# A change to a kernel

A Trainium2 kernel in raw Bass. Each change is traced through the code before it is run; then its result is given, and at the end why.

## The inputs

From the reference program:

~~~python
kernel_name = 'mk_xattn_seq_d2_seqx_r2_c85a3e'
~~~

The reference program's inputs, by name, type and shape:

~~~text
x: float32 [4, 2048, 512]
ctx_1024: float32 [4, 154, 512]
mask_BxS2_bf1: bool [4, 154]
L0_xattn_Wq: float32 [512, 512]
L0_xattn_Wk: float32 [512, 512]
L0_xattn_Wv: float32 [512, 512]
L0_xattn_Wo: float32 [512, 512]
L0_xattn_g_q: float32 [512]
L0_xattn_g_c: float32 [512]
L0_xattn_g_out: float32 [512]
L1_xattn_W_q: float32 [512, 128]
L1_xattn_W_k: float32 [512, 128]
L1_xattn_W_v: float32 [512, 128]
L1_xattn_W_o: float32 [128, 512]
L1_xattn_w1: float32 [512, 512]
L1_xattn_b1: float32 [512]
L1_xattn_w2: float32 [512, 512]
L1_xattn_b2: float32 [512]
~~~

## The kernel

This version passes the check below. Parts that the changes do not touch are left out, as marked.

~~~python
from contextlib import ExitStack
import concourse.bass as bass
from concourse import mybir
F32 = mybir.dt.float32
F16 = mybir.dt.float16
U8 = mybir.dt.uint8
ALU = mybir.AluOpType
ACT = mybir.ActivationFunctionType
AX = mybir.AxisListType
P = 128
D = 512
C = D // P
B, S, SK = 4, 2048, 154
KM = 128
KP = 32
REST = SK - KP
PAD = KM - REST
T = 512
SUB = T // P
NT = B * S // T
TPB = S // T
H0, D0 = 16, 32
H1, D1 = 8, 16
G0 = H0 // 4
G1 = H1 // 4
EPS = 1e-6
WS = 64.0
UNIT = 2 * SK
K0_BLK, K0_ST, K0_V, K0_VR = G0 * 4 * SK, H0 * SK, 2 * (D + 4 * 32 + 32), 2 * 4 * D0
IMG0 = K0_BLK + K0_ST + K0_V + K0_VR
K1_ST, K1_BLK, K1_V, K1_VR = H1 * SK, H1 * SK, 2 * H1 * 32, 2 * G1 * 32
IMG1 = K1_ST + K1_BLK + K1_V + K1_VR
VAL = K0_V // 2
class Steps:
    def __init__(self, names):
        self.names = names.split() if isinstance(names, str) else list(names)
        assert len(set(self.names)) == len(self.names)
        self.at = {n: i + 1 for i, n in enumerate(self.names)}
    def upto(self, turn, name):
        return turn * len(self.names) + self.at[name]
def nums(fmt, n):
    return [fmt.format(i) for i in range(n)]
def order_qm():
    return ["q0", "q1"] + [n for m in range(2, G0) for n in nums("m{}", 8 * m - 8)[8 * m - 16:] + [f"q{m}"]] \
        + nums("m{}", 32)[16:]
def order_scores():
    names = nums("r{}", 4) + nums("s0{}", 4)
    for g in range(G0 - 1):
        n = g + 1
        names += [f"s{n}0", f"s{n}1", f"w{g}", f"s{n}2", f"s{n}3", f"v{g}"]
    return names + [f"w{G0 - 1}", f"v{G0 - 1}"]
WEIGHTS = ("wk", "wv", "wq", "wo", "w1", "w2")
SMALLS = ("small_k", "small_v", "small_q", "small_o")
def by_chunks(*names):
# ... lines 55 to 61 stand in the diff
    return [f"kt{m}", f"ks{m}", f"km{m}", f"kb{m}"]
# ... lines 63 to 69 stand in the diff
              + ["ql0", "ql1"] + nums("mx{}", 8) + ["ql2"] + nums("mx{}", 16)[8:] + ["ql3"] + nums("mx{}", 32)[16:])
POOL_F = Steps(["r"] + nums("xl{}", C))
PE_A = Steps(order_scores() + nums("y{}", SUB))
ACT_A = Steps(nums("er{}", 4) + [n for g in range(G0) for n in nums(f"e{g}" + "{}", 4)]
              + nums("oh{}", G0) + nums("sqy{}", SUB))
DVE_A = Steps(nums("o{}", G0) + ["dt", "dg", "rc"] + "rb0 on0 rb1 on1 rb2 on2 rb3 on3".split()
              + nums("y{}", SUB))
POOL_A = Steps(nums("ol{}", G0))
PE_B = Steps(nums("x2t{}", SUB) + ["q"] + nums("m{}", 16) + ["mt"]
             + [n for g in range(G1) for n in [f"r{g}"] + nums(f"s{g}" + "{}", 4) + [f"v{g}"]]
             + nums("xo{}", C) + nums("h{}", C) + nums("f{}", C))
ACT_B = Steps([n for s in range(SUB) for n in (f"xf{s}", f"x2h{s}")] + ["qh", "negm"] + [n for g in range(G1) for n in [f"er{g}"] + nums(f"e{g}" + "{}", 4)]
              + ["oh"] + nums("xh{}", C) + nums("h{}", C))
DVE_B = Steps("ms0 ms1 x2_0 ms2 x2_1 x2l0 ms3 x2_2 x2l1 x2_3 x2l2 x2l3".split() + ["ql"] + nums("mx{}", 16) + ["od0", "rc0", "on0", "od1", "rc1", "on1", "ot", "ol"]
              + ["xo0", "xo1", "xl0", "xo2", "xl1", "xo3", "xl2", "xl3"]
              + [n for f in range(C) for n in (f"hh{f}", f"hl{f}")] + nums("f{}", C))
POOL_B = Steps(nums("ry{}", SUB) + nums("xb{}", C))
def in_turn(units, banks):
    return [(u, banks[i % len(banks)]) for i, u in enumerate(units)]
RING_F = in_turn(PE_F.names, (0, 1))
READER_F = {"xb": ("dve", f"xn{C - 1}"), **{f"q{m}": ("dve", f"ql{m}") for m in range(G0)},
            **{f"m{n}": ("dve", f"mx{n}") for n in range(32)}, "mt": ("act", "negm")}
RING_A = in_turn([n for n in PE_A.names if n[0] not in "wv"], (0, 1))
READER_A = {**{f"s{g}{j}": ("act", f"e{g}{j}") for g in range(G0) for j in range(4)},
            **{f"r{q}": ("act", f"er{q}") for q in range(4)}, **{f"y{s}": ("dve", f"y{s}") for s in range(SUB)}}
RING_B = in_turn(nums("x2t{}", SUB) + ["q"] + nums("m{}", 16) + ["mt"] + [n for g in range(G1) for n in [f"r{g}"] + nums(f"s{g}" + "{}", 4)] \
    + nums("xo{}", C) + nums("h{}", C) + nums("f{}", C), (0, 1))
READER_B = {**{f"x2t{s}": ("dve", f"x2l{s}") for s in range(SUB)}, "q": ("dve", "ql"), **{f"m{n}": ("dve", f"mx{n}") for n in range(16)}, "mt": ("act", "negm"),
            **{f"s{g}{j}": ("act", f"e{g}{j}") for g in range(G1) for j in range(4)},
            **{f"r{g}": ("act", f"er{g}") for g in range(G1)}, **{f"xo{m}": ("dve", f"xo{m}") for m in range(C)},
            **{f"h{f}": ("act", f"h{f}") for f in range(C)}, **{f"f{m}": ("dve", f"f{m}") for m in range(C)}}
QS0 = D0 ** -0.5 / WS
QS1 = D1 ** -0.5 / WS
def bank_before(ring, unit):
    same = [u for u, bank in ring if bank == dict(ring)[unit]]
    k = same.index(unit)
    return (same[k - 1], 0) if k else (same[-1], 1)
def bank_f(unit):
    return dict(RING_F)[unit]
def bank_a(unit):
    return dict(RING_A)[unit]
def bank_b(unit):
    return dict(RING_B)[unit]
def static_first(t):
    return isinstance(t, int) and t == 0
def early(t):
    return isinstance(t, int) and t < 2
def static_last(t):
    return isinstance(t, int) and t == NT - 1
def batch_of(t):
    return t // TPB
def build(nc, x, xt, ctx, ctx_t, mask, mask_t, wq, wk, wv, wo, gq, gc, gout, wq1, wk1, wv1, wo1, w1t, b1, w2t, b2, out):
    stack = ExitStack()
    with stack:
# ... lines 124 to 127 left out
        WQ, WO, W1, W2 = (sb(n, [P, 2, C, D], F16) for n in ("WQ", "WO", "W1", "W2"))
# ... lines 129 to 151 left out
        ybuf = sb("ybuf", [P, SUB, D])
        AT = sb("AT", [P, 2, C, T], F16)
        Qs = sb("Qs", [P, 2, G0, T], F16)
        Qst = sb("Qst", [P, H0, T], F16)
        Pr = sb("Pr", [P, 12, T])
        Ou = ybuf
        AO = sb("AO", [P, 2, C, T], F16)
        DT = sb("DT", [P, 2, T])
        mx = sb("mx", [P, SUB, H0])
        negs = sb("negs", [64, T], F16)
        negm, negm1 = negs[0:H0, :], negs[32:32 + H1, :]
        dq = sb("dq", [P, G0, T // 32])
        rq = sb("rq", [P, G0, T // 32])
        junk = sb("junk", [P, D], F16)
        ss, r1, ssy, ry = (sb(n, [P, SUB]) for n in ("ss", "r1", "ssy", "ry"))
        ms, msy = sb("ms", [P, SUB]), sb("msy", [P, SUB])
        XT = sb("XT", [P, C, T])
        XH = sb("XH", [P, 2, 2, C, T], F16)
        XS, HS = XH[:, 0, :, :, :], XH[:, 1, :, :, :]
        Q1s = sb("Q1s", [P, 2, T], F16)
        Q1st = sb("Q1st", [P, 4, T], F16)
        OD = sb("OD", [P, G1, T])
        rq1 = sb("rq1", [P, G1, T // 32])
        O1s = sb("O1s", [P, 2, T], F16)
        mx1 = sb("mx1", [P, SUB, H1])
        Ht = sb("Ht", [P, 2, T])
        outb = sb("outb", [P, 2, D])
        mrow_u8 = sb("mrow_u8", [P, B * SK], U8)
        mcol_u8, mrem_u8 = (sb(n, [P, B], U8) for n in ("mcol_u8", "mrem_u8"))
        quad, par, sel = sb("quad", [P, 4]), sb("par", [P, 2]), sb("sel", [P, H1])
        inside = sb("inside", [P, 1])
        mcol, mrem, mquad = (sb(n, [P, B]) for n in ("mcol", "mrem", "mquad"))
        cnt, cntv, cntm, cntr = (sb(n, [P, B]) for n in ("cnt", "cntv", "cntm", "cntr"))
        ksum, kmean = sb("ksum", [P, 2, B]), sb("kmean", [P, 2, B])
        ssc, msc, rsc = (sb(n, [P, B + 1]) for n in ("ssc", "msc", "rsc"))
        scl, sclr = sb("scl", [P, B]), sb("sclr", [P, 2])
        junk2 = sb("junk2", [P, D], F16)
        def flat_f32(buf, pattern):
            return buf.bitcast(F32).rearrange(pattern)
        context = flat_f32(AO[:, :, :, :], "p a c t -> p (a c t)").rearrange("p (b d) -> p b d", b=B)
        context_rest = DT[:, 0, :]
        ctx32 = Pr[:, 5:10, :].rearrange("p s t -> p (s t)")[:, 0:C * B * SK].rearrange("p (c n) -> p c n", c=C)
        spare = XH[:, :, :, :, :].rearrange("p x a c t -> p (x a c t)")
        CT = spare[:, 0:2 * C * B * SK].rearrange("p (q c n) -> p q c n", q=2, c=C)
        K1s = spare[:, 2 * C * B * SK:2 * C * B * SK + 4 * B * SK].rearrange("p (b q a k) -> p b q a k", b=B, q=2, a=2)
        CTr = DT[:, 0, :].bitcast(F16).rearrange("p (q c n) -> p q c n", q=2, c=C)
        KT = Pr[:, 0:5, :].bitcast(F16).rearrange("p s t -> p (s t)")[:, 0:2 * G0 * B * SK].rearrange(
            "p (b q m k) -> p b q m k", b=B, q=2, m=G0)
        KF = flat_f32(Qs[:, :, :, :], "p q m t -> p (q m t)")[:, 0:2 * B * SK].rearrange("p (s b k) -> p s b k", s=2, b=B)
        VE = Pr[:, 5:11, :].rearrange("p s t -> p (s t)")[:, 0:B * VAL].rearrange("p (b n) -> p b n", b=B)
        VRs = Pr[:, 11, :]
        V1s = OD[:, :, :].rearrange("p g (x h k) -> p (g x) h k", x=2, h=H1)
# ... lines 204 to 210 stand in the diff
        pairs = [stack.enter_context(nc.psum_tensor(f"pair{i}", [P, 2, T], F32)) for i in range(4)]
        psum = [pair[:, i, :] for pair in pairs for i in range(2)]
        ring_f, ring_a, ring_b, bank_o, bank_d = psum[0:2], psum[2:4], psum[4:6], psum[6], psum[7]
        def dram(name, n, dt):
            return nc.dram_tensor(name, [B * P, n], dt, kind="Internal").ap()
        stacks_d = nc.dram_tensor("stacks_d", [32, B * 2 * H0 * SK], F16, kind="Internal").ap()
        keys_d, keys1_d = dram("keys_d", 2 * G0 * SK, F16), dram("keys1_d", 4 * SK, F16)
        values_d, rest_d = dram("values_d", VAL, F32), dram("rest_d", 4 * D0, F32)
        values1_d, rest1_d = dram("values1_d", H1 * 32, F32), dram("rest1_d", G1 * 32, F32)
        const_ready, weights_in, vec_in = sem("const_ready"), sem("weights_in"), sem("vec_in")
        small_in = {n: sem(f"{n}_in") for n in SMALLS}
        weight_in = {n: sem(f"{n}_in") for n in WEIGHTS}
        weight_g, pool_zero, dve_ones, ones_set = sem("weight_g"), sem("pool_zero"), sem("dve_ones"), sem("ones_set")
        pre_act, pre_pool, pre_pe, pre_dve = (sem(n) for n in ("pre_act", "pre_pool", "pre_pe", "pre_dve"))
        late_in, keys_rest_out = sem("late_in"), sem("keys_rest_out")
        ctx_t_in, ctx_in, mask_in = sem("ctx_t_in"), sem("ctx_in"), sem("mask_in")
        keys_out, stacks_out, keys1_out, values_out, values1_out = (sem(n) for n in ("keys_out", "stacks_out", "keys1_out", "values_out", "values1_out"))
        N_BLK0, N_KEYS0, N_VALUES0, N_IMAGE1 = 16 * 4, 16 * 3, 16 * 2, 16 * 9
        pe_f, act_f, dve_f, pool_f = (sem(n) for n in ("pe_f", "act_f", "dve_f", "pool_f"))
        pe_a, act_a, dve_a, pool_a = (sem(n) for n in ("pe_a", "act_a", "dve_a", "pool_a"))
        pe_b, act_b, dve_b, pool_b = (sem(n) for n in ("pe_b", "act_b", "dve_b", "pool_b"))
        xt_done = sem("xt_done")
        x_in, xres_in, blk0_in, keys0_in, values0_in, kv1_in = (sem(n) for n in ("x_in", "xres_in", "blk0_in", "keys0_in", "values0_in", "kv1_in"))
        stack0_in, stack1_in, max0_in, max1_in = (sem(n) for n in ("stack0_in", "stack1_in", "max0_in", "max1_in"))
        out_done = [sem("out_done0"), sem("out_done1")]
        N_STACK = 12 * 16
        block = stack.enter_context(nc.Block())
        BIG = {"wk": (wk, gc_c, lambda q, c: WKV[:, 0, q, c, :]), "wv": (wv, gc_c, lambda q, c: WKV[:, 1, q, c, :]),
               "wq": (wq, gq_c, lambda q, c: WQ[:, q, c, :]), "wo": (wo, None, lambda q, c: WO[:, q, c, :]),
               "w1": (w1t, None, lambda q, c: W1[:, q, c, :]), "w2": (w2t, None, lambda q, c: W2[:, q, c, :])}
        SMALL = {"small_k": (wk1, lambda q: WKV1[:, 0, q, :, :].rearrange("p c n -> p (c n)")),
                 "small_v": (wv1, lambda q: WKV1[:, 1, q, :, :].rearrange("p c n -> p (c n)")),
                 "small_q": (wq1, lambda q: WQ1[:, q, :, :].rearrange("p c n -> p (c n)")),
                 "small_o": (wo1, lambda q: WO1[:, q, 0, :])}
        @block.sync
        def _(sp):
            def value(v):
                return v if isinstance(v, int) else sp.to_reg(v)
            def load_weight(n):
                sp.dma_start(stage[n][:, :, :], BIG[n][0].rearrange("(c p) n -> p c n", p=P)).then_inc(weight_in[n], 16)
            def load_small(n):
                src = SMALL[n][0].rearrange("(c p) n -> p c n", p=P)
                sp.dma_start(stage_small[n].rearrange("p (c n) -> p c n", c=src.shape[1]), src).then_inc(small_in[n], 16)
            def load_rows(t):
                sp.dma_start(xin[:, :, :], x[bass.ds(t * T, T), :].rearrange("(s p) d -> p s d", p=P)).then_inc(x_in, 16)
            def load_columns(t):
                sp.dma_start(xt_in[:, :, :], xt[bass.ds(t * D, D), :].rearrange("(c p) n -> p c n", p=P)).then_inc(xt_done, 16)
            sp.dma_start(ctx32, ctx_t.rearrange("(c p) n -> p c n", p=P)).then_inc(ctx_t_in, 16)
            load_weight("wk")
            sp.dma_start(context, ctx.rearrange("(b k) d -> k b d", k=SK)[0:KM, :, :]).then_inc(ctx_in, 16)
# ... lines 261 to 263 left out
            load_weight("wq")
# ... lines 265 to 268 left out
            load_small("small_o")
# ... lines 270 to 272 left out
            sp.wait_ge(pre_act, PRE_ACT.upto(0, "wk3"))
            sp.wait_ge(pre_dve, PRE_DVE.upto(0, "wk3"))
            load_weight("wv")
            sp.wait_ge(pre_act, PRE_ACT.upto(0, f"sq{B}"))
            load_weight("wo")
# ... lines 278 to 300 left out
            def store_keys():
                sp.wait_ge(pre_dve, PRE_DVE.upto(0, "kl3"))
# ... lines 303 to 309 left out
            def store_keys1():
                sp.wait_ge(pre_dve, PRE_DVE.upto(0, "k1l1"))
                sp.dma_start(keys1_d.rearrange("(b p) n -> p b n", p=P),
                             K1s.rearrange("p b q a k -> p b (q a k)")).then_inc(keys1_out, 16)
            def store_values1():
                sp.wait_ge(pre_dve, PRE_DVE.upto(0, "v1r"))
# ... lines 316 to 321 left out
            def next_image1(b_):
                if "b" in last_of:
                    sp.wait_ge(pe_b, PE_B.upto(b_, "v1"))
# ... lines 325 to 362 left out
                sp.dma_start(Qst[96:97, :, :], negm).then_inc(max0_in, 16)
            def store(b_, m):
                sp.wait_ge(dve_b, DVE_B.upto(b_, f"f{m}"))
                sp.dma_start(out[bass.ds(b_ * D + m * P, P), :], outb[:, m % 2, :]).then_inc(out_done[m % 2], 16)
            def keep_x(f):
                if not static_first(f):
                    read = value(DVE_A.upto(f - 1, "y3"))
                    sp.wait_ge(dve_a, read)
                sp.dma_start(xres[:, :, :], x[bass.ds(f * T, T), :].rearrange("(s p) d -> p s d", p=P)).then_inc(xres_in, 16)
            def load_x(f):
                if static_last(f):
                    return
                squared = value(ACT_F.upto(f, "sq3"))
                sp.wait_ge(act_f, squared)
                load_rows(f + 1)
            def load_xt(f):
                if static_last(f):
                    return
                hi, lo = value(ACT_F.upto(f, "xh3")), value(POOL_F.upto(f, "xl3"))
                sp.wait_ge(act_f, hi)
                sp.wait_ge(pool_f, lo)
                load_columns(f + 1)
            def step(f, a, b_):
                if b_ is not None:
                    for n in range(3):
                        stack1(b_, n)
                    stack_max1(b_)
                    next_image1(b_)
                if f is not None:
                    keep_x(f)
                    load_x(f)
                    load_xt(f)
                if a is not None:
                    next_keys0(a)
                    next_values0(a)
                if f is not None:
                    for n in range(3):
                        stack0(f, n)
                    next_blocks0(f)
                    stack_max0(f)
                if b_ is not None:
                    for n in range(4):
                        store(b_, n)
            load_x(0)
            sp.wait_ge(pre_act, PRE_ACT.upto(0, "wq3"))
            sp.wait_ge(pre_pool, PRE_POOL.upto(0, "wq3"))
            load_weight("w1")
            store_keys()
            sp.wait_ge(pool_zero, 4)
            sp.wait_ge(dve_ones, 2)
            sp.wait_ge(keys_out, 16)
# ... lines 414 to 425 stand in the diff
            for n in range(3):
                stack0(0, n)
            store_values1()
            store_keys1()
            stack_max0(0)
            sp.wait_ge(values_out, 16 * (B + 1))
            load_values0(0)
            sp.wait_ge(values1_out, 16 * (B + 1))
# ... lines 434 to 439 stand in the diff
                for n in range(TPB):
                    i = TPB * k + (n + 1)
                    last_of[:] = [s for s, ahead in (("f", 2), ("a", 1), ("b", 0)) if (n + 2 + ahead) % TPB == 0]
                    step(i + 2, i + 1, i)
            last_of.clear()
            step(NT - 1, NT - 2, NT - 3)
            step(None, NT - 1, NT - 2)
            step(None, None, NT - 1)
            for k in range(2):
                sp.wait_ge(out_done[k], 2 * 16 * NT)
        @block.gpsimd
        def _(pool):
            pool.memset(ident[:, :], 0.0).then_inc(const_ready, 1)
            pool.memset(quad[:, :], 0.0).then_inc(const_ready, 1)
            pool.memset(par[:, :], 0.0).then_inc(const_ready, 1)
            pool.memset(sel[:, :], 0.0).then_inc(const_ready, 1)
            pool.memset(mhalf[:, :], -0.5).then_inc(const_ready, 1)
            pool.memset(one[:, :], 1.0).then_inc(const_ready, 1)
            pool.memset(inside[:, :], 1.0).then_inc(const_ready, 1)
            pool.wait_ge(const_ready, 7)
            pool.affine_select(out=ident[:, :], in_=ident[:, :], compare_op=ALU.not_equal, fill=1.0, base=0,
                               pattern=[[-1, P]], channel_multiplier=1).then_inc(const_ready, 1)
            pool.affine_select(out=sel[:, :], in_=sel[:, :], compare_op=ALU.is_gt, fill=1.0, base=0,
                               pattern=[[D1, H1]], channel_multiplier=-1).then_inc(const_ready, 1)
            pool.affine_select(out=quad[:, :], in_=quad[:, :], compare_op=ALU.is_gt, fill=1.0, base=0,
                               pattern=[[32, 4]], channel_multiplier=-1).then_inc(const_ready, 1)
            pool.wait_ge(const_ready, 10)
            pool.affine_select(out=sel[:, :], in_=sel[:, :], compare_op=ALU.is_gt, fill=0.0, base=D1,
                               pattern=[[D1, H1]], channel_multiplier=-1).then_inc(const_ready, 1)
            pool.affine_select(out=quad[:, :], in_=quad[:, :], compare_op=ALU.is_gt, fill=0.0, base=32,
                               pattern=[[32, 4]], channel_multiplier=-1).then_inc(const_ready, 1)
            pool.wait_ge(const_ready, 12)
            for j in range(4):
                pool.memset(inside[32 * j:32 * j + PAD, :], 0.0).then_inc(ones_set, 1)
            pool.wait_ge(ones_set, 4)
            pool.memset(K1st[96:98, :, :], 0.0).then_inc(pool_zero, 1)
            pool.wait_ge(pool_zero, 1)
            pool.memset(Kst[96:97, :, :], 1.0).then_inc(pool_zero, 1)
            pool.wait_ge(pool_zero, 2)
            pool.memset(Kblk.rearrange("p m k -> p (m k)").bitcast(F32), 0.0).then_inc(pool_zero, 1)
            pool.memset(K1blk.bitcast(F32), 0.0).then_inc(pool_zero, 1)
            pool.wait_ge(ctx_t_in, 16)
            for c in range(C):
                pool.wait_ge(pre_act, PRE_ACT.upto(0, f"ch{c}"))
                pool.tensor_tensor(CT[:, 1, c, :], ctx32[:, c, :], CT[:, 0, c, :], ALU.subtract).then_inc(pre_pool, 1)
            pool.wait_ge(pre_dve, PRE_DVE.upto(0, "ms"))
            pool.tensor_tensor(rsc[:, :], msc[:, :], mhalf[:, 0:1].to_broadcast([P, B + 1]), ALU.pow).then_inc(pre_pool, 1)
            pool.wait_ge(pre_pool, PRE_POOL.upto(0, f"cl{C - 1}"))
            pool.memset(VE[:, :, D:], 0.0).then_inc(pre_pool, 1)
            pool.memset(V1s[:, :, :, D1:2 * D1], 1.0).then_inc(pool_zero, 1)
            pool.wait_ge(pool_zero, 5)
            def weight_lo(n):
                dst = BIG[n][2]
                for c in range(C):
                    pool.wait_ge(pre_act, PRE_ACT.upto(0, f"{n}{c}"))
                    pool.tensor_tensor(dst(1, c), stage[n][:, c, :], dst(0, c), ALU.subtract).then_inc(pre_pool, 1)
# ... lines 496 to 507 left out
            def add_b2(b_, m):
                pool.wait_ge(dve_b, DVE_B.upto(b_, f"xl{m}"))
                pool.tensor_tensor(XT[:, m, :], XT[:, m, :], b2_c[:, m:m + 1].to_broadcast([P, T]), ALU.add).then_inc(pool_b, 1)
# ... lines 511 to 529 left out
            weight_lo("wq")
            for n in range(4):
                x_lo(0, n)
            for n in ("wv", "wo"):
                weight_lo(n)
# ... lines 535 to 542 left out
        def _(act):
            def weight_hi(n):
                _, g, dst = BIG[n]
                act.wait_ge(weight_in[n], 16)
                for c in range(C):
                    act.activation(dst(0, c), stage[n][:, c, :], ACT.Copy,
                                   scale=WS if g is None else g[:, c:c + 1]).then_inc(pre_act, 1)
            def weight_scaled_hi(n):
                _, g, dst = BIG[n]
                act.wait_ge(weight_in[n], 16)
                for c in range(C):
                    act.activation(stage[n][:, c, :], stage[n][:, c, :], ACT.Copy,
                                   scale=WS if g is None else g[:, c:c + 1]).then_inc(pre_act, 1)
                for c in range(C):
                    act.wait_ge(pre_act, PRE_ACT.upto(0, f"{n}_f{c}"))
                    act.activation(dst(0, c), stage[n][:, c, :], ACT.Copy).then_inc(pre_act, 1)
            def small_hi(n):
                act.wait_ge(small_in[n], 16)
                act.activation(SMALL[n][1](0), stage_small[n], ACT.Copy, scale=WS).then_inc(pre_act, 1)
            def key_hi(m):
                act.wait_ge(pre_dve, PRE_DVE.upto(0, f"kb{m}"))
                act.activation(KT[:, :, 0, m, :], KF[:, m % 2, :, :], ACT.Copy, scale=1.0 / WS).then_inc(pre_act, 1)
            def value_rows(b):
                act.wait_ge(pre_pe, PRE_PE.upto(0, f"v{b}"))
                act.activation(VE[:, b, 0:D], psum[(6, 7, 2, 3)[b]][:, :], ACT.Copy, scale=scl[:, b:b + 1]).then_inc(pre_act, 1)
            def store_values():
                act.wait_ge(pre_act, PRE_ACT.upto(0, f"ve{B - 1}"))
                act.wait_ge(pre_dve, PRE_DVE.upto(0, "er"))
                act.dma_start(values_d.rearrange("(b p) n -> p b n", p=P), VE).then_inc(values_out, 16)
                act.wait_ge(pre_dve, PRE_DVE.upto(0, "vr"))
# ... lines 573 to 615 left out
            def y_sq(a, s):
                act.wait_ge(dve_a, DVE_A.upto(a, f"y{s}"))
                act.activation(AO[:, 0, :, s * P:(s + 1) * P], ybuf[:, s, :].rearrange("p (c n) -> p c n", c=C), ACT.Square,
                               accum_out=ssy[:, s:s + 1]).then_inc(act_a, 1)
            def x2_evac(b_, s):
# ... lines 621 to 624 left out
                act.activation(XT[:, :, s * P:(s + 1) * P], src, ACT.Copy).then_inc(act_b, 1)
# ... lines 626 to 648 left out
            def x_split(b_, m):
                act.wait_ge(dve_b, DVE_B.upto(b_, f"xo{m}"))
                act.activation(XS[:, 0, m, :], XT[:, m, :], ACT.Copy).then_inc(act_b, 1)
# ... lines 652 to 735 left out
                    y_sq(a, 1)
                if f is not None:
                    neg_max(f)
                if a is not None:
                    for n in range(2, 4):
                        y_sq(a, n)
            for v, dst in ((gq, gq_c), (gc, gc_c)):
                act.dma_start(dst[:, :], v).then_inc(vec_in, 16)
            act.dma_start(mrow_u8[:, :], mask.rearrange("(o b) k -> o (b k)", o=1).to_broadcast([P, B * SK])).then_inc(mask_in, 16)
            act.dma_start(mcol_u8[:, :], mask_t[0:KM, :]).then_inc(mask_in, 16)
            for g in range(4):
                act.dma_start(mrem_u8[32 * g:32 * g + 32, :], mask_t[REST:SK, :]).then_inc(mask_in, 16)
            act.wait_ge(ctx_t_in, 16)
            for c in range(C):
                act.activation(CT[:, 0, c, :], ctx32[:, c, :], ACT.Copy).then_inc(pre_act, 1)
            act.wait_ge(weight_g, 2)
            weight_hi("wk")
            act.wait_ge(ctx_in, 16 * (B + 1))
            for b in range(B):
                if b >= 2:
                    act.wait_ge(pre_act, PRE_ACT.upto(0, f"sq{b - 2}"))
                act.activation(junk[:, :] if b % 2 else junk2[:, :], context[:, b, :], ACT.Square,
                               accum_out=ssc[:, b:b + 1]).then_inc(pre_act, 1)
            act.wait_ge(pre_act, PRE_ACT.upto(0, f"sq{B - 2}"))
            act.activation(junk2[:, :], context_rest, ACT.Square, accum_out=ssc[:, B:B + 1]).then_inc(pre_act, 1)
            act.wait_ge(pre_act, PRE_ACT.upto(0, f"sq{B}"))
            for s in range(SUB):
                norm_x(0, s)
            weight_scaled_hi("wq")
            key_hi(0)
            for c in range(C):
                x_hi(0, c)
            small_hi("small_k")
            key_hi(1)
            key_hi(2)
            small_hi("small_v")
            weight_scaled_hi("wv")
            key_hi(3)
            small_hi("small_q")
            small_hi("small_o")
            act.wait_ge(pre_pe, PRE_PE.upto(0, "kk"))
            act.wait_ge(pre_dve, PRE_DVE.upto(0, "sc"))
            for a in range(2):
                act.activation(K1s[:, :, 0, a, :].rearrange("p (h b) k -> p h b k", h=2),
                               pairs[2][:, :, 0:UNIT].rearrange("p h (b k) -> p h b k", b=2), ACT.Copy,
                               scale=par[:, a:a + 1]).then_inc(pre_act, 1)
            act.wait_ge(pre_dve, PRE_DVE.upto(0, "kl3"))
            q_hi(0, 0)
            q_hi(0, 1)
            value_rows(0)
            weight_scaled_hi("wo")
# ... lines 787 to 793 stand in the diff
            store_values()
            neg_max(0)
            act.wait_ge(late_in, 48)
            act.wait_ge(keys_out, 16)
            act.wait_ge(keys_rest_out, 16)
            act.wait_ge(stacks_out, 16 * 4)
# ... lines 800 to 805 stand in the diff
            step(None, NT - 1, NT - 2)
            step(None, None, NT - 1)
        @block.vector
        def _(dve):
            def done(name):
                dve.wait_ge(pre_dve, PRE_DVE.upto(0, name))
            def act_done(name):
                dve.wait_ge(pre_act, PRE_ACT.upto(0, name))
            def pe_done(name):
                dve.wait_ge(pre_pe, PRE_PE.upto(0, name))
            def weight_lo(n, lo=0, hi=C):
                _, g, dst = BIG[n]
                for c in range(lo, hi):
                    act_done(f"{n}{c}")
                    dve.scalar_tensor_tensor(dst(1, c), stage[n][:, c, :], WS if g is None else g[:, c:c + 1],
                                             dst(0, c), ALU.mult, ALU.subtract).then_inc(pre_dve, 1)
            def small_lo(n):
                act_done(n)
                dve.scalar_tensor_tensor(SMALL[n][1](1), stage_small[n], WS, SMALL[n][1](0), ALU.mult,
                                         ALU.subtract).then_inc(pre_dve, 1)
            K_PAIR = (1, 2, 3, 1)
            def key_chain(m):
                src = pairs[K_PAIR[m]][:, :, 0:UNIT]
                kf = KF[:, m % 2, :, :]
                pe_done(f"k{m}")
                dve.tensor_tensor(kf.rearrange("p (h b) k -> p h b k", h=2), src.rearrange("p h (b k) -> p h b k", b=2),
                                  rmask.rearrange("p (h b) k -> p h b k", h=2), ALU.mult).then_inc(pre_dve, 1)
                done(f"kt{m}")
                dve.tensor_reduce(ksum[:, m % 2, :], kf, AX.X, ALU.add).then_inc(pre_dve, 1)
                done(f"ks{m}")
                dve.tensor_tensor(kmean[:, m % 2, :], ksum[:, m % 2, :], cntr[:, :], ALU.mult).then_inc(pre_dve, 1)
                done(f"km{m}")
                for b in range(B):
                    ins = dve.scalar_tensor_tensor(kf[:, b, :], inv[:, b, :], kmean[:, m % 2, b:b + 1], kf[:, b, :],
                                                   ALU.mult, ALU.add)
                ins.then_inc(pre_dve, 1)
            def key_lo(m):
                act_done(f"kh{m}")
                dve.scalar_tensor_tensor(KT[:, :, 1, m, :], KF[:, m % 2, :, :], 1.0 / WS, KT[:, :, 0, m, :],
                                         ALU.mult, ALU.subtract).then_inc(pre_dve, 1)
            def rest_rows():
                pe_done("vr")
                dve.tensor_scalar(VRs, psum[4][:, :], sclr[:, 0:1], None, ALU.mult).then_inc(pre_dve, 1)
            def value_rows1():
                pe_done("vv")
                dve.wait_ge(pool_zero, 5)
                dve.tensor_scalar(V1s[:, :, :, 0:D1], psum[5][:, :].rearrange("p (b h d) -> p b h d", b=B, h=H1), 1.0 / WS, None,
                                  ALU.mult).then_inc(pre_dve, 1)
                dve.tensor_copy(V1rs[:, :, D1:2 * D1], inside[:, :].unsqueeze(2).to_broadcast([P, H1, D1])).then_inc(pre_dve, 1)
                pe_done("vvr")
# ... lines 856 to 899 left out
            def residual_y(a, s):
# ... lines 901 to 903 left out
                dve.scalar_tensor_tensor(ybuf[:, s, :], ring_a[bank_a(f"y{s}")][:, :], 1.0 / WS, xres[:, s, :],
# ... lines 905 to 908 left out
            def norm_y(b_, s):
                dve.wait_ge(pool_b, POOL_B.upto(b_, f"ry{s}"))
                dve.scalar_tensor_tensor(ybuf[:, s, :], ybuf[:, s, :], ry[:, s:s + 1], gout_b[:, :], ALU.mult,
# ... lines 912 to 949 left out
            def residual_x(b_, m):
                dve.wait_ge(pe_b, PE_B.upto(b_, f"xo{m}"))
                dve.scalar_tensor_tensor(XT[:, m, :], ring_b[bank_b(f"xo{m}")][:, :], 1.0 / WS, XT[:, m, :],
                                         ALU.mult, ALU.add).then_inc(dve_b, 1)
            def x_split(b_, m):
                dve.wait_ge(act_b, ACT_B.upto(b_, f"xh{m}"))
                dve.tensor_tensor(XS[:, 1, m, :], XT[:, m, :], XS[:, 0, m, :], ALU.subtract).then_inc(dve_b, 1)
# ... lines 957 to 961 left out
            def residual_out(b_, m):
# ... lines 963 to 966 left out
                dve.scalar_tensor_tensor(outb[:, m % 2, :], ring_b[bank_b(f"f{m}")][:, :], 1.0 / WS, XT[:, m, :],
# ... lines 968 to 1134 left out
            weight_lo("wk")
# ... lines 1136 to 1139 left out
            done("mr0")
            dve.tensor_reduce(sclr[:, 1:2], mquad[:, :], AX.X, ALU.add).then_inc(pre_dve, 1)
            done("mr")
            mean_x(0)
            dve.wait_ge(dve_ones, 2)
            dve.tensor_scalar(par[:, :], par[:, :], 1.0 / WS, None, ALU.mult).then_inc(pre_dve, 1)
            dve.wait_ge(pre_pool, PRE_POOL.upto(0, "r"))
            dve.scalar_tensor_tensor(scl[:, :], rsc[:, 0:B], 1.0 / WS, mcol[:, :], ALU.mult, ALU.mult).then_inc(pre_dve, 1)
            dve.scalar_tensor_tensor(sclr[:, 0:1], rsc[:, B:B + 1], 1.0 / WS, sclr[:, 1:2], ALU.mult, ALU.mult).then_inc(pre_dve, 1)
            pe_done("rb")
            dve.scalar_tensor_tensor(rmask[:, :, 0:KM], inv[:, :, 0:KM], 0.5, psum[0][:, :].rearrange("p (b k) -> p b k", b=B),
                                     ALU.is_lt, ALU.mult)
            dve.scalar_tensor_tensor(rmask[:, :, KM:SK], inv[:, :, KM:SK], 0.5,
                                     psum[1][:, 0:P].rearrange("p (b k) -> p b k", b=B)[:, :, PAD:KP],
                                     ALU.is_lt, ALU.mult).then_inc(pre_dve, 1)
            done("rm")
            done("cntr")
            key_chain(0)
            for c in range(C):
                x_normed(0, c)
            key_lo(0)
            key_chain(1)
            small_lo("small_k")
            key_lo(1)
            key_chain(2)
            key_lo(2)
            key_chain(3)
            small_lo("small_v")
            key_lo(3)
            act_done("k1h1")
            for a in range(2):
                dve.scalar_tensor_tensor(K1s[:, :, 1, a, :].rearrange("p (h b) k -> p h b k", h=2),
                                         pairs[2][:, :, 0:UNIT].rearrange("p h (b k) -> p h b k", b=2), par[:, a:a + 1],
                                         K1s[:, :, 0, a, :].rearrange("p (h b) k -> p h b k", h=2),
                                         ALU.mult, ALU.subtract).then_inc(pre_dve, 1)
            q_lo(0, 0)
            q_lo(0, 1)
            dve.wait_ge(pre_pool, PRE_POOL.upto(0, f"cl{C - 1}"))
            for q in range(2):
                ins = dve.tensor_copy(CTr[:, q, :, :].rearrange("p c (b k) -> p c b k", b=B),
                                      CT[:, q, :, :].rearrange("p c (b k) -> p c b k", b=B)[:, :, :, REST:SK])
            ins.then_inc(pre_dve, 1)
            dve.wait_ge(pre_pool, PRE_POOL.upto(0, "ve"))
            dve.tensor_copy(VE[:, :, D:D + 3 * 33 + 1:33], mcol[:, :].unsqueeze(2).to_broadcast([P, B, 4])).then_inc(pre_dve, 1)
            dve.tensor_tensor(VE[:, :, D + P:D + P + 4], mrem[:, :].unsqueeze(2).to_broadcast([P, B, 4]),
                              quad[:, :].unsqueeze(1).to_broadcast([P, B, 4]), ALU.mult).then_inc(pre_dve, 1)
            small_lo("small_q")
            small_lo("small_o")
            for n in range(8):
                maxima(0, n)
            weight_lo("w1")
# ... lines 1191 to 1197 stand in the diff
            rest_rows()
            for n in range(24, 32):
                maxima(0, n)
            value_rows1()
            dve.wait_ge(pre_pool, PRE_POOL.upto(0, f"wo{C - 1}"))
# ... lines 1203 to 1208 stand in the diff
            step(None, NT - 1, NT - 2)
            step(None, None, NT - 1)
        @block.tensor
        def _(pe):
            PASSES = ((0, 0), (1, 0), (0, 1))
            def split_chunk(dst, lhs, rhs, c, chunks):
                for n, (p, q) in enumerate(PASSES):
                    ins = pe.matmul(dst, lhs(p, c), rhs(q, c), start=c == 0 and n == 0,
                                    stop=c == chunks - 1 and n == len(PASSES) - 1)
                return ins
            def split_matmul(dst, lhs, rhs, chunks):
                for c in range(chunks):
                    ins = split_chunk(dst, lhs, rhs, c, chunks)
                return ins
            def keep_busy(bank, n):
                for _ in range(n):
                    pe.matmul(bank[:, :], WQ[:, 0, 0, 0:P], WQ[:, 1, 0, :], start=True, stop=True)
            def act_done(name):
                pe.wait_ge(pre_act, PRE_ACT.upto(0, name))
            def dve_done(name):
                pe.wait_ge(pre_dve, PRE_DVE.upto(0, name))
            def keys_of(pair, weight):
                for half in range(2):
                    cols = slice(half * UNIT, (half + 1) * UNIT)
                    for c in range(C):
                        if weight == 0 and half == 0:
                            pe.wait_ge(pre_pool, PRE_POOL.upto(0, f"cl{c}"))
                            dve_done(f"wk{c}")
                        ins = split_chunk(pair[:, half, 0:UNIT], lambda p, c: WKV[:, 0, p, c, weight * P:(weight + 1) * P],
                                          lambda q, c: CT[:, q, c, cols], c, C)
                ins.then_inc(pre_pe, 1)
            def values_of(b, k):
                bank = psum[(6, 7, 2, 3)[b]]
                if k == 0 and b in (0, 2):
                    dve_done(f"kt{2 + b // 2}")
                if b == 0:
                    pe.wait_ge(pre_pool, PRE_POOL.upto(0, f"wv{k}"))
                ins = split_chunk(bank[:, :], lambda p, c: CT[:, p, c, b * SK:b * SK + KM], lambda q, c: WKV[:, 1, q, c, :], k, C)
                if k == C - 1:
                    ins.then_inc(pre_pe, 1)
            def values_of_rest(k):
                if k == 0:
                    dve_done("ct")
                ins = split_chunk(psum[4][:, :], lambda p, c: CTr[:, p, c, :], lambda q, c: WKV[:, 1, q, c, :], k, C)
                if k == C - 1:
                    ins.then_inc(pre_pe, 1)
            def values_of_layer1(b):
                ins = split_matmul(psum[5][:, b * P:(b + 1) * P], lambda p, c: CT[:, p, c, b * SK:b * SK + KM],
                                   lambda q, c: WKV1[:, 1, q, c, :], C)
                if b == B - 1:
                    ins.then_inc(pre_pe, 1)
# ... lines 1260 to 1358 left out
            def x2_transpose(b_, s):
# ... lines 1360 to 1363 left out
                for c in range(C):
                    ins = pe.transpose(bank[:, c * P:(c + 1) * P], ybuf[:, s, c * P:(c + 1) * P], ident[:, :])
# ... lines 1366 to 1703 left out
            pe.wait_ge(pre_pool, PRE_POOL.upto(0, "r"))
# ... lines 1705 to 1721 left out
            pe.wait_ge(pre_pool, PRE_POOL.upto(0, "wq3"))
# ... lines 1723 to 1752 left out
            dve_done("v1r")
# ... lines 1754 to 1760 left out
def kernel(x, ctx_1024, mask_BxS2_bf1, L0_xattn_Wq, L0_xattn_Wk, L0_xattn_Wv, L0_xattn_Wo, L0_xattn_g_q,
# ... lines 1762 to 1769 left out
    arrays = {
        "x": np.asarray(x).reshape(B * S, D), "xt": np.asarray(x).reshape(NT, T, D).transpose(0, 2, 1).reshape(NT * D, T), "ctx": np.asarray(ctx_1024).reshape(B * SK, D), "ctx_t": np.asarray(ctx_1024).reshape(B * SK, D).T,
        "mask": np.asarray(mask_BxS2_bf1).view(np.uint8), "mask_t": np.asarray(mask_BxS2_bf1).view(np.uint8).T,
        "wq": L0_xattn_Wq, "wk": L0_xattn_Wk, "wv": L0_xattn_Wv, "wo": L0_xattn_Wo,
# ... lines 1774 to 1785 left out
~~~

## The check

Each version is built for the chip and then run in the instruction-level simulator with its race detector on. The run must end, and the outputs must be finite and agree with the reference within bounds. A version can fail by a data race, a semaphore race, a deadlock, NaN or inf, wrong values, a read of memory that it has not written, or a refusal by the build. The simulator fills memory that was never written with NaN and refuses most reads of bytes that still belong to an earlier tile.

## Change 1, to the kernel above

~~~diff
--- before.py
+++ after.py
@@ -55,7 +55,7 @@
     return [f"{n}{c}" for n in names for c in range(C)]
 PRE_ACT = Steps(nums("ch{}", C) + by_chunks("wk") + nums("sq{}", B + 1) + by_chunks("wq_f", "wq") + ["kh0", "small_k", "kh1", "kh2", "small_v"]
                 + by_chunks("wv_f", "wv") + ["kh3", "small_q", "small_o", "k1h0", "k1h1", "ve0"] + by_chunks("wo_f", "wo", "w1")
-                + ["ve1"] + by_chunks("w2") + ["ve2", "ve3"])
+                + ["ve1", "ve2", "ve3"] + by_chunks("w2"))
 PRE_POOL = Steps(nums("cl{}", C) + ["r", "ve"] + by_chunks("wq", "wv", "wo"))
 PRE_PE = Steps("k0 rb k1 k2 k3 kk".split() + nums("v{}", B) + ["vr", "vv", "vvr"])
 def key_steps(m):
@@ -63,7 +63,7 @@
 PRE_DVE = Steps(["inv", "cnt", "cntv", "cntm", "cntr", "mc", "mg"] + by_chunks("wk") + ["ms", "mr0", "mr", "pw", "sc", "scr", "rm"]
                 + key_steps(0) + ["kl0"] + key_steps(1) + ["small_k", "kl1"] + key_steps(2) + ["kl2"] + key_steps(3)
                 + ["small_v", "kl3", "k1l0", "k1l1", "ct", "e", "er", "small_q", "small_o"]
-                + by_chunks("w1", "w2") + ["vr", "v1", "v1r0", "v1r"])
+                + by_chunks("w1") + ["vr", "v1", "v1r0", "v1r"] + by_chunks("w2"))
 PE_F = Steps(["xb"] + order_qm() + ["mt"])
 ACT_F = Steps(nums("sq{}", SUB) + nums("xh{}", C) + nums("qh{}", G0) + ["negm"])
 DVE_F = Steps(["ms"] + nums("xn{}", C)
@@ -204,7 +204,7 @@
         V1rs = Ht[:, 1, T - H1 * 32:].rearrange("p (h k) -> p h k", h=H1)
         inv = Ht[:, :, :].rearrange("p a t -> p (a t)")[:, 0:B * SK].rearrange("p (b k) -> p b k", b=B)
         rmask = outb[:, :, :].rearrange("p a t -> p (a t)")[:, 0:B * SK].rearrange("p (b k) -> p b k", b=B)
-        stage = {"wk": ybuf, "wv": ybuf, "wq": XT, "wo": context, "w1": XT, "w2": ybuf}
+        stage = {"wk": ybuf, "wv": ybuf, "wq": XT, "wo": context, "w1": XT, "w2": XT}
         stage_small = {n: xres[:, i, :] for i, n in enumerate(SMALLS)}
         WKV = Qst[:, :, :].rearrange("p (w q c) n -> p w q c n", w=2, q=2)
         WKV1 = Q1st[:, :, :].rearrange("p (w q) (c n) -> p w q c n", w=2, c=C)
@@ -414,12 +414,6 @@
             load_blocks0(0)
             store_stacks()
             load_xt(0)
-            sp.wait_ge(pre_act, PRE_ACT.upto(0, "small_o"))
-            sp.wait_ge(pre_dve, PRE_DVE.upto(0, "small_o"))
-            keep_x(0)
-            sp.wait_ge(pre_act, PRE_ACT.upto(0, "wv3"))
-            sp.wait_ge(pre_pool, PRE_POOL.upto(0, "wv3"))
-            load_weight("w2")
             sp.wait_ge(stacks_out, 16 * 4)
             load_keys0(0)
             sp.wait_ge(pre_pe, PRE_PE.upto(0, "vvr"))
@@ -434,6 +428,12 @@
             sp.wait_ge(keys1_out, 16)
             load_image1(0)
             sp.wait_ge(keys_rest_out, 16)
+            sp.wait_ge(pre_act, PRE_ACT.upto(0, "small_o"))
+            sp.wait_ge(pre_dve, PRE_DVE.upto(0, "small_o"))
+            keep_x(0)
+            sp.wait_ge(pre_act, PRE_ACT.upto(0, f"w1{C - 1}"))
+            sp.wait_ge(pre_dve, PRE_DVE.upto(0, f"w1{C - 1}"))
+            load_weight("w2")
             step(1, 0, None)
             step(2, 1, 0)
             with sp.Fori(0, (NT - 4) // TPB) as k:
@@ -787,7 +787,6 @@
             weight_hi("w1")
             value_rows(1)
             q_hi(0, 2)
-            weight_hi("w2")
             value_rows(2)
             q_hi(0, 3)
             value_rows(3)
@@ -800,6 +799,7 @@
             act.wait_ge(values_out, 16 * (B + 1))
             step(1, 0, None)
             act.wait_ge(keys1_out, 16)
+            weight_hi("w2")
             step(2, 1, 0)
             with act.Fori(1, NT - 2) as i:
                 step(i + 2, i + 1, i)
@@ -1191,7 +1191,6 @@
             q_lo(0, 2)
             for n in range(8, 16):
                 maxima(0, n)
-            weight_lo("w2")
             q_lo(0, 3)
             for n in range(16, 24):
                 maxima(0, n)
@@ -1203,6 +1202,7 @@
             dve.wait_ge(late_in, 48)
             step(1, 0, None)
             dve.wait_ge(values1_out, 16 * (B + 1))
+            weight_lo("w2")
             step(2, 1, 0)
             with dve.Fori(1, NT - 2) as i:
                 step(i + 2, i + 1, i)
~~~

### Trace

1. Hunks in order.
   - `PRE_ACT`: `ve2 ve3` move ahead of the four `w2` steps, which become last.
   - `PRE_DVE`: the `w2` steps move behind `vr v1 v1r0 v1r` and become last.
   - `stage["w2"]`: `ybuf` becomes `XT`.
   - Sync, removal: the `small_o` waits, `keep_x(0)`, the `wv3` waits on `pre_act` and `pre_pool`, and the w2 load leave their place after `load_xt(0)`.
   - Sync, insertion: `small_o` waits, `keep_x(0)`, waits for `w13` on `pre_act` and `pre_dve`, then the w2 load, all after `keys_rest_out`.
   - ACT: `weight_hi("w2")` moves to just before `step(2, 1, 0)`.
   - DVE: `weight_lo("w2")` moves to the same point.

2. Do the counts still match the increments? ACT issues ve0, four wo_f, four wo, four w1, ve1, ve2, ve3 and then, after `step(1, 0, None)`, w20..w23. `q_hi` falls under the `qh` names of `ACT_F`. That is the new list. DVE issues w10..w13, `rest_rows` (vr), `value_rows1` (v1, v1r0, v1r), then w2. `store_values` waits for `ve3`, now four lower, and its increment is still the ve3 one. The lists agree.

3. Shape of the new stage: `XT` is [128, 4, 512] F32, and `ybuf` is [P, SUB, D] = [128, 4, 512]. `stage[n][:, c, :]` indexes both alike, and the DMA rearrangement fits. ACT and DVE already read w1 from `XT` with the same calls, so the operands are legal.

4. Does the w2 DMA overwrite w1 while it is being read? Readers are `weight_hi("w1")` on ACT and `weight_lo("w1")` on DVE; the load waits for both last steps. The earlier tenant wq had to be finished before the w1 load (`wq3` on `pre_act` and `pre_pool`). No reader is left.

5. The removed `wv3` waits guarded `ybuf` against the w2 DMA, which no longer goes there. The next writers of `ybuf` (`Ou`, then `residual_y`) run on DVE in `step(1, 0, None)`. Is Pool done reading wv? DVE waits for `PRE_POOL.upto(0, "wo3")` first, and Pool does `("wv", "wo")` in that order, each wv chunk after its ACT step. Both readers of wv are covered by that wait.

6. Can the sync queue stall? Before the moved block it waits for `vvr`, `v1r`, `values_out`, `keys1_out`, `values1_out` and `keys_rest_out`. `vr`, `v1` and `v1r` no longer come behind w2, and ve2 and ve3 no longer need the w2 load, so `values_out` is reachable. `keep_x(0)` supplies `xres_in` for `residual_y` in `step(1, 0, None)`; no printed preamble producer needs it. In sync's `step(1, 0, None)`, `keep_x(1)` waits for DVE_A y3 of turn 0, and `keep_x(0)` stands earlier. ACT reaches `weight_hi("w2")` with the load already issued. DVE then waits only for ACT's w2 steps. No cycle appears; the PE preamble is partly left out.

7. Is `XT` touched in `step(1, 0, None)`? Its printed users `x2_evac`, `residual_x`, `x_split`, `add_b2` and `residual_out` all take `b_`, here None. So w2 stays intact until its readers come.

8. Does `x2_evac(0, 0)` on ACT overwrite `XT` before DVE's `weight_lo("w2")` has read it? `x2_evac` needs `x2t0` from PE, which transposes `ybuf` after DVE's `x2_0` from `norm_y`. `norm_y(0, 0)` follows `weight_lo("w2")` on the DVE queue, strict FIFO by the Trainium skill's TensorE page. The exact waits at the transpose are left out, but their data dependence is this one. ACT's own w2 reads precede DVE's, through `act_done`.

9. PE used to get w2 through `dve_done("v1r")`, whose count included it. Now it does not. Is the first read of `W2` ordered? The f matmuls of b=0 consume `HS`, whose steps `hh`, `hl` are DVE_B steps after `x2_0`, hence after `weight_lo("w2")`, which itself waited for all hi halves. The passing code relies on the same in-order completion in `key_chain`, where four instructions share one increment on the last. W1 stays before `v1r`, so its cover is unchanged.

10. `xres`: the smalls staged there are read by ACT and DVE; the moved waits for `small_o` keep both ahead of `keep_x(0)`.

11. Weighing: the riskiest access is PE's first read of `W2`, now without a count on `pre_dve`. It is closed by `hl` in `DVE_B`, produced behind `weight_lo("w2")` on the same queue. `XT` reuse is closed by the w1 waits and the `x2_0` chain. The remaining doubt lies in left-out PE waits. The forecast is that the version passes.

Verdict before the run: it passes the check (chance of passing: 86 in 100).

### Result

The version passed the check.

## Why change 1 passed

A near version read memory that it had not written, or went out of bounds:

~~~text
RuntimeError: Attempt to read data for sbuf tensor W2 (id: 9) accessed memory that's uninitialized
~~~

From that version to this one:

~~~diff
--- before.py
+++ after.py
@@ -205,5 +205,5 @@
         inv = Ht[:, :, :].rearrange("p a t -> p (a t)")[:, 0:B * SK].rearrange("p (b k) -> p b k", b=B)
         rmask = outb[:, :, :].rearrange("p a t -> p (a t)")[:, 0:B * SK].rearrange("p (b k) -> p b k", b=B)
-        stage = {"wk": ybuf, "wv": ybuf, "wq": XT, "wo": context, "w1": XT, "w2": ybuf}
+        stage = {"wk": ybuf, "wv": ybuf, "wq": XT, "wo": context, "w1": XT, "w2": XT}
         stage_small = {n: xres[:, i, :] for i, n in enumerate(SMALLS)}
         WKV = Qst[:, :, :].rearrange("p (w q c) n -> p w q c n", w=2, q=2)
@@ -415,10 +415,4 @@
             store_stacks()
             load_xt(0)
-            sp.wait_ge(pre_act, PRE_ACT.upto(0, "small_o"))
-            sp.wait_ge(pre_dve, PRE_DVE.upto(0, "small_o"))
-            keep_x(0)
-            sp.wait_ge(pre_act, PRE_ACT.upto(0, "wv3"))
-            sp.wait_ge(pre_pool, PRE_POOL.upto(0, "wv3"))
-            load_weight("w2")
             sp.wait_ge(stacks_out, 16 * 4)
             load_keys0(0)
@@ -435,4 +429,10 @@
             load_image1(0)
             sp.wait_ge(keys_rest_out, 16)
+            sp.wait_ge(pre_act, PRE_ACT.upto(0, "small_o"))
+            sp.wait_ge(pre_dve, PRE_DVE.upto(0, "small_o"))
+            keep_x(0)
+            sp.wait_ge(pre_act, PRE_ACT.upto(0, f"w1{C - 1}"))
+            sp.wait_ge(pre_dve, PRE_DVE.upto(0, f"w1{C - 1}"))
+            load_weight("w2")
             step(1, 0, None)
             step(2, 1, 0)
@@ -800,4 +800,5 @@
             step(1, 0, None)
             act.wait_ge(keys1_out, 16)
+            weight_hi("w2")
             step(2, 1, 0)
             with act.Fori(1, NT - 2) as i:
@@ -1202,4 +1203,5 @@
             step(1, 0, None)
             dve.wait_ge(values1_out, 16 * (B + 1))
+            weight_lo("w2")
             step(2, 1, 0)
             with dve.Fori(1, NT - 2) as i:
~~~

The easiest place to break was the move itself: the w2 split leaves the preamble, so the counts, the staging buffer and the first use of `W2` must still line up. `weight_hi("w2")` and `weight_lo("w2")` now stand just before `step(2, 1, 0)`. That is ahead, on ACT and DVE, of the first `b_` turn, whose `f` matmuls are the likely first readers; those matmuls stand in left-out lines.

The near version had neither call. Its step lists already put `w2` last in `PRE_ACT` and `PRE_DVE`, so `dve_done("v1r")` and the `ve3` wait could be met with no `w2` step done. Nothing wrote `W2`, and the message names a read of the tensor `W2` as uninitialized. The reading instruction is not named; PE is likely the reader.

The code decides the rest. The w2 load waits for the `w1` steps on `pre_act` and `pre_dve`, so `XT` is free. ACT issues `value_rows(2)` and `value_rows(3)` before it waits for `weight_in["w2"]`, so sync's `values_out` wait, ahead of the load, can be met. `norm_y` follows `weight_lo("w2")` on DVE, and `XT` is refilled by `x2_evac` only after the transpose of `ybuf`.

The trace in hindsight. The forecast was right. Step 9 decided it: it asks how the first read of `W2` is ordered once `v1r` no longer counts the w2 steps. Step 6 closes the other real risk, the order of `ve3` and the load. 

Step 8 rests on left-out transpose waits, as it says. Step 9 rests on unprinted `f` matmuls reading `HS`, and on later DVE steps implying earlier ones are complete; the Trainium skill's TensorE page gives strict FIFO for DVE, while its VectorE page warns that this alone does not make a same-engine read safe. Step 7 covers only printed users of `XT`. The pass settles these doubts for the simulator; a chip run is not run.

To carry over. When a preamble weight split is moved past a wait that used to count it, check that its producer calls still stand on each engine before the first turn that reads the weight, and that the staging load does not wait on work queued behind that split.
